# A change to a kernel

A Trainium2 kernel in raw Bass. Each change is traced through the code before it is run; then its result is given, and at the end why.

## The inputs

The reference program's inputs, by name, type and shape:

~~~text
L0_attn_x: float32 [1, 2048, 512]
L0_attn_ln1_g: float32 [512]
L0_attn_ln1_b: float32 [512]
L0_attn_ln2_g: float32 [512]
L0_attn_ln2_b: float32 [512]
L0_attn_tm_decay: float32 [512]
L0_attn_tm_first: float32 [512]
L0_attn_tm_mk: float32 [1, 1, 512]
L0_attn_tm_mv: float32 [1, 1, 512]
L0_attn_tm_mr: float32 [1, 1, 512]
L0_attn_Wk: float32 [512, 512]
L0_attn_Wv: float32 [512, 512]
L0_attn_Wr: float32 [512, 512]
L0_attn_Wo: float32 [512, 512]
L0_attn_cm_mk: float32 [1, 1, 512]
L0_attn_cm_mr: float32 [1, 1, 512]
L0_attn_Wkey: float32 [2048, 512]
L0_attn_Wval: float32 [512, 2048]
L0_attn_Wcr: float32 [512, 512]
L0_ffn_w_gate_up: float32 [4096, 512]
L0_ffn_w_down: float32 [512, 2048]
~~~

## The kernel

This version passes the check below. Parts that the changes do not touch are left out, as marked.

~~~python
from contextlib import ExitStack
import concourse.bass as bass
from concourse import mybir
ALU = mybir.AluOpType
ACT = mybir.ActivationFunctionType
F32 = mybir.dt.float32
F32R = mybir.dt.float32r
P = 128
H = 512
INNER = 2048
TOKENS = 2048
KT = H // P
BT = 512
BLOCKS = TOKENS // BT
SUBS = BT // P
EPS = 1e-5
# ... lines 17 to 32 left out
PAIRS = BLOCKS // 2
KEY_UNITS = INNER // (2 * P)
GATE_UNITS = INNER // P
KEYS = PAIRS * KEY_UNITS
UNITS = KEYS + PAIRS * GATE_UNITS
FIRST = (0, KEY_UNITS, KEYS, KEYS + GATE_UNITS)
# ... lines 39 to 45 stand in the diff
A11, A12, A22, S1, S2, S3, S4 = range(SEVEN)
B11, B21, B22, T4, T1, T2, T3 = range(SEVEN)
MADE_ORDER = (B11, T3, T2, B21, T1, T4, B22)
def stage_of(u):
    return max(n for n in range(STAGE_COUNT) if FIRST[n] <= u)
def stage_start(u):
    return u in FIRST
def is_key(u):
    return u < KEYS
def chunk_of(u):
# ... lines 56 to 67 stand in the diff
    g, b = divmod(h, 2)
# ... lines 69 to 77 stand in the diff
    x_blocks = x.rearrange("o (b s p) h -> (o b) p s h", p=P, s=SUBS)
    out_blocks = out.rearrange("o (b s p) h -> (o b) p s h", p=P, s=SUBS)
    with ExitStack() as ctx:
        def sb(name, shape, dt=F32):
            return ctx.enter_context(nc.sbuf_tensor(name, shape, dt))
        def sem(name):
            return ctx.enter_context(nc.semaphore(name))
        ident = sb("ident", [P, P])
# ... lines 86 to 88 left out
        moments = sb("moments", [P, SUBS, 6])
        stats1 = sb("stats1", [P, BLOCKS, SUBS, 2])
        stats2 = sb("stats2", [P, SUBS, 2])
        var_eps = sb("var_eps", [P, 2, SUBS])
        rstd1 = sb("rstd1", [P, BLOCKS, 2, SUBS])
        rstd2 = sb("rstd2", [P, SUBS])
        minus_half = sb("minus_half", [P, 2, SUBS])
        TILE = 4 * BT
        AT_OPERAND = 0
        AT_WEIGHTS = AT_OPERAND + BLOCKS * KT * 2 * TILE
        AT_FEAT = AT_WEIGHTS + 16 * 2 * TILE
        AT_RESID = AT_FEAT + 4 * KT * BLOCKS * (1 + BT)
# ... lines 101 to 106 left out
        def at(name, offset, shape, dt=F32):
            return nc.alloc_sbuf_tensor_at(name, shape, dt, offset=base + offset)
        operand = at("operand", AT_OPERAND, [P, BLOCKS, KT, 2, BT], F32R)
        weights = at("weights", AT_WEIGHTS, [P, 16, 2, 512], F32R)
        feat = at("feat", AT_FEAT, [P, KT, BLOCKS, 1 + BT])
        resid = at("resid", AT_RESID, [P, BLOCKS, SUBS, H])
        made = at("made", AT_MADE, [P, RING, BT])
        staging = at("staging", AT_STAGING, [P, STAGES, 512])
        e2 = at("e2", AT_E2, [P, BT])
        ROW = 2 * TILE
        LEFT = 2 * SEVEN * HALF * 4
        combo = at("combo", AT_OPERAND, [P, SEVEN, 2, 2, BT], F32R)
        raw = [at("raw0", AT_OPERAND + SEVEN * 4 * TILE, [P, KT, BT]),
               at("raw1", AT_WEIGHTS + 12 * ROW, [P, KT, BT])]
# ... lines 121 to 131 stand in the diff
        bank = [ctx.enter_context(nc.psum_tensor(f"bank{i}", [P, 512], F32)) for i in range(8)]
        A, B = bank[:4], bank[4:]
# ... lines 134 to 139 stand in the diff
            return early(item) if item < EARLY else staging[:, item % STAGES, :]
        def token_tile(b, s):
            return feat[:, s, b, 1:1 + BT]
        def place(kind, b, k, part):
            if kind == "cr" and b == BLOCKS - 1:
                return last_cr[:, k, part, :]
            if kind == "cr":
                return weights[:, (ROW_K, ROW_V)[b % 2] + k, part, :]
            return operand[:, slot_of(kind, b), k, part, :]
        def combined(c, k):
            return {B11: raw[0][:, k, :], T2: raw[0][:, k, :], B21: raw[0][:, k + 2, :], T4: raw[0][:, k + 2, :],
                    T1: raw[1][:, k, :], B22: raw[1][:, k + 2, :], T3: extra[:, k, :]}[c]
        def made_at(n):
            return made[:, n % RING, :]
# ... lines 154 to 159 left out
        x1_kept = [sem(f"x1_kept{b}") for b in range(BLOCKS)]
        gate_kept = [sem(f"gate_kept{b}") for b in range(BLOCKS)]
# ... lines 162 to 165 left out
        ln_moments, ln_stats, ln_var = sem("ln_moments"), sem("ln_stats"), sem("ln_var")
        ln_rstd, half_set = sem("ln_rstd"), sem("half_set")
# ... lines 168 to 174 left out
        g_e2, g_done = sem("g_e2"), sem("g_done")
        xn_ready, o_psum, x1_ready = sem("xn_ready"), sem("o_psum"), sem("x1_ready")
        z2_ready, t2_psum, h2_ready = sem("z2_ready"), sem("t2_psum"), sem("h2_ready")
# ... lines 178 to 183 stand in the diff
        p1, p2, p3, p4, p5, p6, p7 = (sem(f"product{n}") for n in range(1, 8))
        x_copied, seventh_copied = sem("x_copied"), sem("seventh_copied")
        z_seeded, v_summed = sem("z_seeded"), sem("v_summed")
        silu_done, gated = sem("silu_done"), sem("gated")
# ... lines 188 to 194 stand in the diff
        def silu_by(u, n):
            return (4 * u if is_key(u) else 4 * KEYS + 2 * (u - KEYS)) + n + 1
        KEY_TILES = ((0, 0), (0, 1), (1, 1), (1, 0))
        block = ctx.enter_context(nc.Block())
        @block.sync
        def _(sp):
            def load(item, source):
                if item >= EARLY + STAGES:
                    sp.wait_ge(item_done, item - STAGES + 1)
                sp.dma_start(staging[:, item % STAGES, :], source).then_inc(staged[item % STAGES], 16)
            def load_early(items):
                for item in items:
                    sp.dma_start(early(item), wts[item]).then_inc(early_loaded[item], 16)
            def load_x_again(b):
                sp.wait_ge(op_made, operand_at("v", b) + KT)
                sp.dma_start(feat[:, :, b, 1:1 + BT], x_blocks[b]).then_inc(x_again[b], 16)
            def keep_x1(b):
                sp.wait_ge(x_onto[b], 16)
                sp.dma_start(kept_x1[b], resid[:, b]).then_inc(x1_kept[b], 16)
            def keep_gate(b):
                sp.wait_ge(sr_ready, SUBS * (b + 1))
                sp.dma_start(kept_gate[b], feat[:, :, b % 2, 1:1 + BT]).then_inc(gate_kept[b], 16)
            def load_quart(u):
# ... lines 218 to 227 stand in the diff
                        sp.wait_ge(cr_psum, SUBS * BLOCKS)
                    else:
                        sp.wait_ge(right_lo, t - 1)
                    n = t % (2 * KEY_UNITS) if t < 2 * KEYS else 2 * KEY_UNITS + (t - 2 * KEYS) % GATE_UNITS
                    sp.dma_start(tall_staged[t % 2][:], tall[n]).then_inc(tall_loaded[t % 2], 16)
# ... lines 233 to 245 stand in the diff
            sp.dma_start(ident[:], identity).then_inc(ident_loaded, 16)
            load_early(range(ITEM_R, ITEM_K))
            sp.dma_start(resid[:, 1], x_blocks[1]).then_inc(x_loaded[0], 16)
            load_early(range(ITEM_K, ITEM_V))
            for b in range(2, BLOCKS):
                sp.dma_start(resid[:, b], x_blocks[b]).then_inc(x_loaded[b - 1], 16)
# ... lines 252 to 263 left out
            keep_gate(1)
            keep_x1(3)
            keep_gate(2)
# ... lines 267 to 289 stand in the diff
            def three_passes(acc, left, right, first, last):
                pe.matmul(acc, left(0), right(0), start=first, stop=False)
                pe.matmul(acc, left(0), right(1), start=False, stop=False)
                return pe.matmul(acc, left(1), right(0), start=False, stop=last)
            def product(acc, u, a, c, fresh):
                if stage_start(u):
                    pe.wait_ge(combo_lo, 2 * (SEVEN * stage_of(u) + MADE_ORDER.index(c) + 1))
                wts_of = left[u % 2]
                for k in range(2):
                    hi, lo = (wts_of[:, part, a, k * P:(k + 1) * P] for part in range(2))
                    pe.matmul(acc[:], hi, combo[:, c, k, 0, :], start=fresh and k == 0, stop=False, skip_group_check=True)
                    pe.matmul(acc[:], hi, combo[:, c, k, 1, :], start=False, stop=False, skip_group_check=True)
                    mm = pe.matmul(acc[:], lo, combo[:, c, k, 0, :], start=False, stop=k == 1, skip_group_check=True)
                return mm
            def features(kind, b, item, row, banks, done, bank_free, by_operand, between=None):
                def weight(j, k, part):
                    return weights[:, row + k, part, j * P:(j + 1) * P]
                if by_operand:
                    for k in range(KT):
# ... lines 309 to 316 left out
                        for j in range(KT):
                            mm = pe.matmul(banks[j][:], weight(j, k, 0), place(kind, b, k, 1), start=False,
# ... lines 319 to 323 left out
                else:
                    for j in range(KT):
                        bank_free(j)
                        for k in range(KT):
# ... lines 328 to 330 left out
                            mm = three_passes(banks[j][:], lambda p: weight(j, k, p),
                                              lambda p: place(kind, b, k, p), k == 0, k == KT - 1)
                        mm.then_inc(done, 1)
            def tokens(kind, b, item, row, done, bank_free):
                for s in range(SUBS):
                    bank_free(s)
                    for k in range(KT):
# ... lines 338 to 340 left out
                        mm = three_passes(B[s][:], lambda p: place(kind, b, k, p)[:, s * P:(s + 1) * P],
                                          lambda p: weights[:, row + k, p, :], k == 0, k == KT - 1)
                    mm.then_inc(done, 1)
            def transposes(source, banks, done, bank_free):
                for k in range(KT):
                    bank_free(k)
                    for s in range(SUBS):
                        mm = pe.transpose(banks[k][:, s * P:(s + 1) * P], source(s)[:, k * P:(k + 1) * P], ident[:])
                    mm.then_inc(done, 1)
            def first_norm1():
                for s in range(SUBS):
                    pe.wait_ge(z1_ready, s + 1)
                    for k in range(KT):
                        mm = pe.transpose(A[k][:, s * P:(s + 1) * P], resid[:, 0, s, k * P:(k + 1) * P], ident[:])
# ... lines 355 to 384 left out
            def norm2(b):
# ... lines 386 to 391 left out
                transposes(lambda s: token_tile(b, s), A, t2_psum, bank_free)
            def channel_receptance(b):
                def bank_free(s):
                    if b:
                        pe.wait_ge(sr_ready, SUBS * (b - 1) + s + 1)
# ... lines 397 to 405 stand in the diff
                after = [j for j in range(BLOCKS) if NORM3_AFTER[j] <= n < NORM3_AFTER[j] + SUBS]
                if after:
                    pe.wait_ge(t3_kept, SUBS * after[0] + s + 1)
                elif n >= SUBS:
                    pe.wait_ge(added, n - SUBS + 1)
# ... lines 411 to 417 stand in the diff
                for s in range(SUBS):
# ... lines 419 to 439 stand in the diff
                    pe.wait_ge(silu_done, silu_by(u - 1, 2))
                else:
                    pe.wait_ge(gated, 2 * (u - KEYS))
                product(V, u, S3, T3, True).then_inc(p7, 1)
                some(0)
                pe.wait_ge(x_copied, u + 1)
                product(Y, u, S2, T2, False).then_inc(p6, 1)
                product(X, u, A12, B21, False).then_inc(p2, 1)
                some(1)
                pe.wait_ge(z_seeded, u + 1)
                product(Y, u, S1, T1, False).then_inc(p5, 1)
# ... lines 451 to 453 left out
                product(Y, u, S4, B22, False).then_inc(p3, 1)
# ... lines 455 to 477 left out
            norm2(3)
            channel_receptance(2)
# ... lines 480 to 488 stand in the diff
                act.wait_ge(staged[parity], 8 * (item - parity) + (16 - 8 * EARLY))
                act.activation(weights[:, row, 0, :], staging[:, parity, :], ACT.Copy).then_inc(w_hi, 1)
            def early_hi(item, row):
                for k in range(KT):
                    act.wait_ge(early_loaded[item + k], 16)
                    act.activation(weights[:, row + k, 0, :], early(item + k), ACT.Copy).then_inc(w_hi, 1)
# ... lines 495 to 497 left out
            def operand_hi(kind, b, k):
                n = operand_at(kind, b) + k
                act.wait_ge(op_made, n + 1)
                act.activation(place(kind, b, k, 0), made[:, n % RING, :], ACT.Copy).then_inc(op_hi, 1)
# ... lines 502 to 560 left out
            def rest_of_ck(b):
# ... lines 562 to 566 left out
                else:
                    act.wait_ge(combo_lo, 2 * SEVEN)
                for k in range(KT):
                    act.activation(raw[b % 2][:, k, :], feat[:, k, b, 0:BT], ACT.Copy,
                                   scale=rest[:, MIXES["ck"], k:k + 1]).then_inc(ck_rest, 1)
            def channel_receptance(b):
# ... lines 573 to 576 left out
                else:
                    act.wait_ge(gate_kept[b - 2], 16)
                for s in range(SUBS):
                    act.wait_ge(cr_psum, SUBS * b + s + 1)
# ... lines 581 to 594 stand in the diff
                    g, i = t // 2, t % 2
                    act.wait_ge(tall_loaded[i], 16 * (g + 1))
                    if g >= 2:
                        act.wait_ge(out_psum, 2 * SUBS * (g - 1))
                    else:
                        act.wait_ge(cr_psum, SUBS * BLOCKS)
                    act.activation(right[:, g % 2, i, 0, :], tall_staged[i][:], ACT.Copy).then_inc(right_hi, 1)
            def combo_hi_of(stage, c):
                if stage:
                    act.wait_ge(used[c], FIRST[stage])
                else:
                    act.wait_ge(o_psum, SUBS * BLOCKS)
                if c in (T1, T2, T3, T4):
                    act.wait_ge(t_made, 8 * stage + 2 * ((T3, T1, T2, T4).index(c) + 1))
                elif stage < 2:
                    act.wait_ge(ck_made, 2 * KT * (stage + 1))
                else:
                    act.wait_ge(t3_kept, 2 * SUBS * (stage - 1))
# ... lines 613 to 621 stand in the diff
                if u:
                    act.wait_ge(inner_lo, tile - RING + 1)
                else:
                    act.wait_ge(op_lo, OPERANDS)
                act.activation(made_at(tile), source[:], ACT.Silu).then_inc(silu_done, 1)
                if u == 0 and n == 0:
                    act.wait_ge(ck_made, KT * BLOCKS)
                    act.wait_ge(gate_kept[BLOCKS - 2], 16)
                    act.wait_ge(gate_kept[BLOCKS - 1], 16)
                act.wait_ge(silu_done, tile + 1)
                inner_hi_tile(tile, 2 * u + b, i)
            def gate_tile(u, b, source):
                tile = 4 * KEYS + 2 * (u - KEYS) + b
                act.wait_ge(inner_lo, tile - RING + 1)
                act.activation(made_at(tile), source[:], ACT.Silu).then_inc(silu_done, 1)
            def gated_hi(u):
                for b in range(2):
                    n = 2 * (u - KEYS) + b
# ... lines 640 to 648 stand in the diff
                after = stage_of(u + 1) if u + 1 < UNITS and stage_start(u + 1) else None
                act.wait_ge(p1, u + 1)
                if u:
                    act.wait_ge(silu_done, silu_by(u - 1, 3 if is_key(u - 1) else 1))
                else:
                    act.wait_ge(sr_ready, SUBS * BLOCKS)
                act.activation(Y[:], X[:], ACT.Copy).then_inc(x_copied, 1)
                if after is not None:
                    combo_hi_of(after, B11)
# ... lines 658 to 660 left out
                act.activation(seventh[:], V[:], ACT.Copy).then_inc(seventh_copied, 1)
                if u == 0:
                    rest_of_ck(2)
                if u > KEYS:
# ... lines 665 to 684 stand in the diff
                if is_key(u):
                    act.wait_ge(p4, u + 1)
# ... lines 687 to 689 left out
                act.wait_ge(p3, u + 1)
                if is_key(u):
# ... lines 692 to 756 left out
        def _(dve):
# ... lines 758 to 784 left out
            def norm_stats(n, tile_of, stats, again=False):
                for s in range(SUBS):
                    dve.bn_stats(moments[:, s, :], tile_of(s)).then_inc(ln_moments, 1)
                for s in range(SUBS):
                    dve.wait_ge(ln_moments, SUBS * n + s + 1)
                    dve.bn_aggr(stats[:, s, :], moments[:, s, :]).then_inc(ln_stats, 1)
                dve.wait_ge(ln_stats, SUBS * (n + 1))
                if again:
                    var_of_both(stats[:, :, 1], slice(None), ln_var)
                else:
                    dve.tensor_scalar(var_eps[:, 0], stats[:, :, 1], EPS, None, ALU.add).then_inc(ln_var, 1)
# ... lines 796 to 869 left out
            def norm2(b):
                dve.wait_ge(ln_rstd, BLOCKS + b)
                for s in range(SUBS):
                    dve.tensor_scalar(token_tile(b, s), resid[:, b, s, :], stats2[:, s, 0:1], rstd2[:, s:s + 1],
                                      ALU.subtract, ALU.mult).then_inc(z2_ready, 1)
            def mix_cr(b):
                n = operand_at("cr", b)
                for k in range(KT):
                    dve.wait_ge(cr_rest, KT * b + k + 1)
                    tile = made[:, (n + k) % RING, :]
                    dve.scalar_tensor_tensor(out=tile, in0=feat[:, k, b, 1:1 + BT],
                                             scalar=vec[:, 5 + MIXES["cr"], k:k + 1], in1=tile,
                                             op0=ALU.mult, op1=ALU.add).then_inc(op_made, 1)
            def mix_ck(b):
                for k in range(KT):
                    dve.wait_ge(ck_rest, KT * b + k + 1)
                    tile = raw[b % 2][:, k, :]
                    dve.scalar_tensor_tensor(out=tile, in0=feat[:, k, b, 1:1 + BT],
# ... lines 888 to 899 stand in the diff
                    dve.wait_ge(item_done, ITEMS)
                if stage < 2:
                    dve.wait_ge(ck_made, 2 * KT * (stage + 1))
                else:
                    dve.wait_ge(t3_kept, 2 * SUBS * (stage - 1))
                for k in range(2):
                    dve.tensor_tensor(combined(T3, k), raw[1][:, k + 2, :], raw[1][:, k, :],
                                      ALU.subtract).then_inc(t_made, 1)
                for k in range(2):
                    dve.tensor_tensor(raw[1][:, k, :], raw[1][:, k, :], raw[0][:, k, :],
                                      ALU.subtract).then_inc(t_made, 1)
            def combo_lo_of(stage, c):
                for k in range(2):
                    dve.wait_ge(combo_hi, 2 * (SEVEN * stage + MADE_ORDER.index(c)) + k + 1)
                    dve.tensor_tensor(combo[:, c, k, 1, :], combined(c, k), combo[:, c, k, 0, :].bitcast(F32),
                                      ALU.subtract).then_inc(combo_lo, 1)
            def make_t2(stage):
                dve.wait_ge(combo_lo, 2 * (SEVEN * stage + MADE_ORDER.index(B11) + 1))
                dve.wait_ge(t_made, 8 * stage + 4)
                for k in range(2):
                    dve.tensor_tensor(raw[0][:, k, :], raw[1][:, k + 2, :], raw[1][:, k, :],
                                      ALU.subtract).then_inc(t_made, 1)
            def make_t4(stage):
                dve.wait_ge(combo_lo, 2 * (SEVEN * stage + MADE_ORDER.index(B21) + 1))
                dve.wait_ge(t_made, 8 * stage + 6)
# ... lines 925 to 932 stand in the diff
                    dve.wait_ge(x1_kept[b], 16)
# ... lines 934 to 955 stand in the diff
                if u == 0:
                    dve.wait_ge(sr_ready, SUBS * BLOCKS)
                elif is_key(u - 1):
                    dve.wait_ge(silu_done, silu_by(u - 1, 1))
                dve.tensor_tensor(Z[:], Y[:], seventh[:], ALU.add).then_inc(z_seeded, 1)
            def sum_v(u):
                dve.wait_ge(p5, u + 1)
                dve.tensor_tensor(V[:], Y[:], seventh[:], ALU.add).then_inc(v_summed, 1)
            def gate(u, b):
                n = 2 * (u - KEYS) + b
# ... lines 966 to 969 left out
                    dve.wait_ge(v_summed, u + 1)
                tile = made_at(4 * KEYS + n)
# ... lines 972 to 1021 stand in the diff
            first_norm1()
            constants()
# ... lines 1024 to 1074 left out
            combo_lo_of(0, B11)
            make_t2(0)
            combo_lo_of(0, T3)
            edge(3, h2_ready)
            mix_cr(3)
            combo_lo_of(0, T2)
            combo_lo_of(0, B21)
            make_t4(0)
            combo_lo_of(0, T1)
            combo_lo_of(0, T4)
# ... lines 1085 to 1093 stand in the diff
                pool.tensor_tensor(weights[:, row, 1, :], raw, weights[:, row, 0, :].bitcast(F32),
                                   ALU.subtract).then_inc(item_done, 1)
            def matrix_lo(item, row, rows=range(KT)):
# ... lines 1097 to 1099 left out
            def x_added(b):
                pool.wait_ge(z2_ready, SUBS * (b + 1))
                pool.dma_start(resid[:, b], x_blocks[b], accum_op=ALU.add).then_inc(x_onto[b], 16)
            def operand_lo(kind, b, tiles=range(KT)):
                n = operand_at(kind, b)
                for k in tiles:
                    pool.wait_ge(op_hi, n + k + 1)
                    pool.tensor_tensor(place(kind, b, k, 1), made[:, (n + k) % RING, :],
                                       place(kind, b, k, 0).bitcast(F32), ALU.subtract).then_inc(op_lo, 1)
            def first_norm1():
                for s in range(SUBS):
                    pool.wait_ge(first_var, 2 * (s + 1))
                    pool.tensor_tensor(rstd1[:, 0, :, s], var_eps[:, :, s], minus_half[:, :, s],
                                       ALU.pow).then_inc(first_rstd, 1)
            def norm1(b):
                pool.wait_ge(ln_var, 2 * b)
                pool.tensor_tensor(rstd1[:, b], var_eps[:], minus_half[:], ALU.pow).then_inc(ln_rstd, 1)
            def norm(n):
# ... lines 1118 to 1127 stand in the diff
                    pool.wait_ge(right_hi, t + 1)
                    pool.tensor_tensor(right[:, g % 2, i, 1, :], tall_staged[i][:],
                                       right[:, g % 2, i, 0, :].bitcast(F32), ALU.subtract).then_inc(right_lo, 1)
            def inner_lo_tile(n, h, i):
                pool.wait_ge(inner_hi, n + 1)
                pool.tensor_tensor(inner[:, h % 3, i, 1, :], made_at(n), inner[:, h % 3, i, 0, :].bitcast(F32),
                                   ALU.subtract).then_inc(inner_lo, 1)
            def gated_lo(u):
                for b in range(2):
                    inner_lo_tile(4 * KEYS + 2 * (u - KEYS) + b, 2 * chunk_of(u) + b, u % 2)
# ... lines 1138 to 1150 stand in the diff
                        inner_lo_tile(4 * u + n, 2 * u + KEY_TILES[n][0], KEY_TILES[n][1])
            pool.memset(minus_half[:], -0.5).then_inc(half_set, 1)
# ... lines 1153 to 1195 left out
def kernel(**inputs):
# ... lines 1197 to 1206 left out
    pieces = []
# ... lines 1208 to 1211 left out
    wide = [quarters(w_key[n * HALF:n * HALF + P], w_key[n * HALF + P:(n + 1) * HALF]) for n in range(KEY_UNITS)]
# ... lines 1213 to 1230 left out
~~~

## The check

Each version is built for the chip and then run in the instruction-level simulator with its race detector on. The run must end, and the outputs must be finite and agree with the reference within bounds. A version can fail by a data race, a semaphore race, a deadlock, NaN or inf, wrong values, a read of memory that it has not written, or a refusal by the build. The simulator fills memory that was never written with NaN and refuses most reads of bytes that still belong to an earlier tile. The race detector takes semaphore waits and drains, with what follows from them, as order. Queue order serves between TensorE's matmuls and transposes, except in the row-tile case below; on another engine it does not order a compute instruction's write after an earlier compute instruction's read, whatever the distance. It also counts as data races, when nothing orders them, two engines on one PSUM bank and 32-partition quadrant, reads included; two matmuls from different row tiles of one tiling mode into one bank and quadrant; and two Pool instructions in which different Q7 cores both read or both write the same 16 partitions, the cores being counted from each operand's start partition. A wait on an engine's compute instruction covers its earlier compute instructions. Most reads of SBUF or PSUM bytes last written under another tensor's name are refused, padding included.

## Change 1, to the kernel above

~~~diff
--- before.py
+++ after.py
@@ -39,7 +39,6 @@
 STAGE_COUNT = len(FIRST)
 CHUNKS = 2 * KEYS
 HALVES = 2 * CHUNKS
-TAIL = (HALVES - 2, HALVES - 1)
 SEVEN = 7
 HALF = 2 * P
 QUARTERS = 4
@@ -56,12 +55,18 @@
     return u if u < KEYS else KEYS + (u - KEYS) // 2
 def pair_of_chunk(g):
     return (g // KEY_UNITS) % 2 if g < KEYS else (g - KEYS) // KEY_UNITS
-def halves_in(u):
-    if u == 0:
-        return ()
+LAG = SUBS // 2
+def tiles_until(u):
     if u < KEYS:
-        return (2 * (u - 1), 2 * (u - 1) + 1)
-    return (u + KEYS - 2,)
+        return 2 * SUBS * u
+    return SUBS * (u + KEYS - 1) - LAG
+def tiles_in(u, slot):
+    first, last = (tiles_until(u - 1), tiles_until(u)) if u else (0, 0)
+    if u == KEYS:
+        return (first + slot // 2,) if slot % 2 == 0 else ()
+    share = (last - first) // 4
+    return tuple(range(first + share * slot, first + share * (slot + 1)))
+TILES = SUBS * HALVES
 def block_of_half(h):
     return 2 * pair_of_chunk(h // 2) + h % 2
 def inner_tiles_by(h):
@@ -69,9 +74,20 @@
     if g < KEYS:
         return 4 * g + 2 * b + 2
     return 4 * KEYS + 4 * (g - KEYS) + 2 + b + 1
-FIN_UNIT = (KEY_UNITS + 1, KEY_UNITS + 4, KEYS + 1, KEYS + 5)
-NORM3_UNIT = tuple(u + 2 for u in FIN_UNIT)
-NORM3_AFTER = tuple(SUBS * (halves_in(u)[-1] + 1) for u in NORM3_UNIT)
+FIN_UNIT = (KEY_UNITS + 1, KEY_UNITS + 3, KEYS + 3, KEYS + 7)
+NORM3_UNIT = tuple(u + 3 for u in FIN_UNIT)
+NORM3_AFTER = tuple(tiles_until(u) for u in NORM3_UNIT)
+SUMS_UNIT = (None, 4, KEYS - 1, FIRST[3] - 4)
+FRESH = tuple(u for u in range(UNITS) if stage_of(u) % 2 == 0)
+def is_fresh(u):
+    return stage_of(u) % 2 == 0
+def fresh_until(u):
+    return len([f for f in FRESH if f < u])
+def weights_of(u):
+    return u % KEY_UNITS if is_key(u) else KEY_UNITS + (u - KEYS) % GATE_UNITS
+def same_parity(us, u):
+    return len([f for f in us if f <= u and f % 2 == u % 2])
+CACHED = tuple(u for u in range(UNITS) if not is_fresh(u))
 VECTORS = ["ln1_g", "ln1_b", "ln2_g", "ln2_b", "tm_first", "tm_mr", "tm_mk", "tm_mv", "cm_mr", "cm_mk"]
 MIXES = {"r": 0, "k": 1, "v": 2, "cr": 3, "ck": 4}
 def build(nc, x, wts, wide, tall, vectors, identity, out):
@@ -121,11 +137,13 @@
         quart = at("quart", AT_WEIGHTS + 14 * ROW, [P, 2 * QUARTERS, HALF])
         left = [at("left0", AT_WEIGHTS + 8 * ROW, [P, 2, SEVEN, HALF], F32R),
                 at("left1", AT_WEIGHTS, [P, 2, SEVEN, HALF], F32R)]
+        left_back = [at("left_back0", AT_WEIGHTS + 8 * ROW, [P, 2, SEVEN, HALF]),
+                     at("left_back1", AT_WEIGHTS, [P, 2, SEVEN, HALF])]
         tall_staged = [at("tall_staged0", AT_WEIGHTS + 8 * ROW + LEFT, [P, H]),
                        at("tall_staged1", AT_WEIGHTS + LEFT, [P, H])]
         right = at("right", AT_WEIGHTS + 4 * ROW, [P, 2, 2, 2, H], F32R)
-        inner = at("inner", AT_FEAT, [P, 3, 2, 2, BT], F32R)
-        fin = at("fin", AT_FEAT + 12 * TILE, [P, SUBS, H])
+        inner = at("inner", AT_FEAT, [P, 4, 2, 2, BT], F32R)
+        fin = raw
         last_cr = at("last_cr", AT_RESID, [P, KT, 2, BT], F32R)
         extra = staging
         seventh = e2
@@ -134,6 +152,8 @@
         X, Y, V, Z = B
         kept = nc.dram_tensor("kept", (2, BLOCKS, P, SUBS, H), F32, kind="Internal").ap()
         kept_gate, kept_x1 = kept[0], kept[1]
+        kept_left = nc.dram_tensor("kept_left", (KEY_UNITS + GATE_UNITS, P, 2, SEVEN, HALF), F32,
+                                   kind="Internal").ap()
         def early(item):
             return feat[:, item % KT, 2 + item // KT, 1:1 + BT]
         def landing(item):
@@ -178,6 +198,8 @@
         cr_psum, sr_ready = sem("cr_psum"), sem("sr_ready")
         quart_loaded, sums_done = sem("quart_loaded"), sem("sums_done")
         left_hi, left_lo = sem("left_hi"), sem("left_lo")
+        left_kept = [sem(f"left_kept{n}") for n in range(2)]
+        left_loaded = [[sem(f"left_loaded{n}_{part}") for part in range(2)] for n in range(2)]
         tall_loaded = [sem(f"tall_loaded{n}") for n in range(2)]
         right_hi, right_lo = sem("right_hi"), sem("right_lo")
         t_made, combo_hi, combo_lo = sem("t_made"), sem("combo_hi"), sem("combo_lo")
@@ -188,7 +210,7 @@
         inner_hi, inner_lo = sem("inner_hi"), sem("inner_lo")
         out_psum, added = sem("out_psum"), sem("added")
         fin_loaded = [sem(f"fin_loaded{n}") for n in range(2)]
-        x2_gated, x2_made = sem("x2_gated"), sem("x2_made")
+        x2_gated, x2_made, x2_moments = sem("x2_gated"), sem("x2_made"), sem("x2_moments")
         z3_ready, t3_psum, t3_kept = sem("z3_ready"), sem("t3_psum"), sem("t3_kept")
         out_stored = sem("out_stored")
         used = {B11: p1, T3: p7, T2: p6, B21: p2, T1: p5, T4: p4, B22: p3}
@@ -218,10 +240,19 @@
                 if u == 0:
                     sp.wait_ge(o_psum, SUBS * BLOCKS)
                 else:
-                    sp.wait_ge(left_lo, 2 * u)
-                    sp.wait_ge(left_hi, 2 * u)
-                n = u % KEY_UNITS if is_key(u) else KEY_UNITS + (u - KEYS) % GATE_UNITS
-                sp.dma_start(quart[:, 0:QUARTERS, :], wide[n]).then_inc(quart_loaded, 16)
+                    sp.wait_ge(left_lo, 2 * fresh_until(u))
+                    sp.wait_ge(left_hi, 2 * fresh_until(u))
+                sp.dma_start(quart[:, 0:QUARTERS, :], wide[weights_of(u)]).then_inc(quart_loaded, 16)
+            def keep_left(u):
+                sp.wait_ge(left_lo, 2 * (fresh_until(u) + 1))
+                sp.dma_start(kept_left[weights_of(u)], left[u % 2][:].bitcast(F32)).then_inc(left_kept[u % 2], 16)
+            def load_left(u):
+                if u - 2 in FRESH:
+                    sp.wait_ge(left_kept[u % 2], 16 * same_parity(FRESH, u))
+                sp.wait_ge(p3, u - 1)
+                for part, a in ((0, slice(0, 3)), (1, slice(3, SEVEN))):
+                    sp.dma_start(left_back[u % 2][:, :, a, :],
+                                 kept_left[weights_of(u)][:, :, a, :]).then_inc(left_loaded[u % 2][part], 16)
             def load_tall(u):
                 for t in (2 * u, 2 * u + 1) if is_key(u) else (KEYS + u,):
                     if t < 2:
@@ -233,13 +264,10 @@
             def load_fin(j, s):
                 if s >= 2:
                     sp.wait_ge(x2_made, SUBS * j + s - 1)
-                elif j:
-                    sp.wait_ge(t3_psum, SUBS * j)
-                else:
-                    sp.wait_ge(x1_kept[0], 16)
-                    sp.wait_ge(gate_kept[BLOCKS - 1], 16)
-                sp.dma_start(fin[:, 2 * (s % 2), :], kept_gate[j][:, s, :]).then_inc(fin_loaded[s % 2], 16)
-                sp.dma_start(fin[:, 2 * (s % 2) + 1, :], kept_x1[j][:, s, :]).then_inc(fin_loaded[s % 2], 16)
+                else:
+                    sp.wait_ge(combo_lo, 2 * SEVEN * (2 + j // 2))
+                sp.dma_start(fin[j % 2][:, 2 * (s % 2), :], kept_gate[j][:, s, :]).then_inc(fin_loaded[s % 2], 16)
+                sp.dma_start(fin[j % 2][:, 2 * (s % 2) + 1, :], kept_x1[j][:, s, :]).then_inc(fin_loaded[s % 2], 16)
             for n in range(SUBS):
                 sp.dma_start(resid[:, 0, n], x_blocks[0][:, n, :]).then_inc(x_first[n], 16)
             sp.dma_start(vec[:], vectors).then_inc(vec_loaded, 16)
@@ -267,23 +295,31 @@
             load_quart(1)
             keep_gate(3)
             load_tall(0)
+            keep_left(0)
             for u in range(1, UNITS):
                 load_tall(u)
-                if u + 1 < UNITS:
+                if u + 1 in FRESH:
                     load_quart(u + 1)
+                if u + 1 in CACHED:
+                    load_left(u + 1)
+                if u in FRESH:
+                    keep_left(u)
                 for j in range(BLOCKS):
+                    if u == FIN_UNIT[j] - 1:
+                        load_fin(j, 0)
+                        load_fin(j, 1)
                     if u == FIN_UNIT[j]:
-                        for s in range(SUBS):
-                            load_fin(j, s)
+                        load_fin(j, 2)
+                        load_fin(j, 3)
                 if u == FIRST[3] + 4:
                     for b in range(2):
                         sp.wait_ge(added, SUBS * (2 * (KEYS + KEY_UNITS)))
                         sp.dma_start(out_blocks[b], resid[:, b]).then_inc(out_stored, 16)
-            for h in TAIL:
-                for s in range(SUBS):
-                    sp.wait_ge(added, SUBS * h + s + 1)
-                    sp.dma_start(out_blocks[block_of_half(h)][:, s, :],
-                                 resid[:, block_of_half(h), s]).then_inc(out_stored, 16)
+            for n in range(TILES - 2 * SUBS, TILES):
+                h, s = divmod(n, SUBS)
+                sp.wait_ge(added, n + 1)
+                sp.dma_start(out_blocks[block_of_half(h)][:, s, :],
+                             resid[:, block_of_half(h), s]).then_inc(out_stored, 16)
             sp.wait_ge(out_stored, 16 * (2 + 2 * SUBS))
         @block.tensor
         def _(pe):
@@ -397,9 +433,9 @@
                     else:
                         pe.wait_ge(x1_ready, SUBS * (BLOCKS - 1) + s + 1)
                 tokens("cr", b, ITEM_CR, ROW_CR, cr_psum, bank_free)
-            def out_half(h, s):
+            def out_tile(n):
+                h, s = divmod(n, SUBS)
                 g = h // 2
-                n = SUBS * h + s
                 if s == 0:
                     pe.wait_ge(inner_lo, inner_tiles_by(h))
                     pe.wait_ge(right_lo, 2 * g + 2)
@@ -411,7 +447,7 @@
                 else:
                     pe.wait_ge(h2_ready, KT * BLOCKS)
                 for i in range(2):
-                    mm = three_passes(A[s][:], lambda p: inner[:, h % 3, i, p, s * P:(s + 1) * P],
+                    mm = three_passes(A[s][:], lambda p: inner[:, h % 4, i, p, s * P:(s + 1) * P],
                                       lambda p: right[:, g % 2, i, p, :], i == 0, i == 1)
                 mm.then_inc(out_psum, 1)
             def norm3(j):
@@ -419,21 +455,24 @@
                     pe.wait_ge(z3_ready, SUBS * j + s + 1)
                     pe.wait_ge(added, NORM3_AFTER[j] - SUBS + s + 1)
                     for k in range(KT):
-                        mm = pe.transpose(A[s][:, k * P:(k + 1) * P], fin[:, s, k * P:(k + 1) * P], ident[:])
+                        mm = pe.transpose(A[s][:, k * P:(k + 1) * P], fin[j % 2][:, s, k * P:(k + 1) * P], ident[:])
                     mm.then_inc(t3_psum, 1)
             def unit(u):
-                pieces = [(h, s) for h in halves_in(u) for s in range(SUBS)]
-                share = len(pieces) // 4
-                def some(n):
-                    for h, s in pieces[share * n:share * (n + 1)]:
-                        out_half(h, s)
-                pe.wait_ge(left_lo, 2 * u + 1)
+                def some(slot):
+                    for n in tiles_in(u, slot):
+                        out_tile(n)
+                def left_there(part):
+                    if u in FRESH:
+                        pe.wait_ge(left_lo, 2 * fresh_until(u) + part + 1)
+                    else:
+                        pe.wait_ge(left_loaded[u % 2][part], 16 * same_parity(CACHED, u))
+                left_there(0)
                 if u:
                     pe.wait_ge(silu_done, silu_by(u - 1, 0))
                 else:
                     pe.wait_ge(sr_ready, SUBS * (BLOCKS - 1) + 1)
                 product(X, u, A11, B11, True).then_inc(p1, 1)
-                pe.wait_ge(left_lo, 2 * u + 2)
+                left_there(1)
                 if u == 0:
                     pe.wait_ge(sr_ready, SUBS * (BLOCKS - 1) + 3)
                 elif is_key(u - 1):
@@ -480,9 +519,8 @@
             channel_receptance(3)
             for u in range(UNITS):
                 unit(u)
-            for h in TAIL:
-                for s in range(SUBS):
-                    out_half(h, s)
+            for n in range(tiles_until(UNITS - 1), TILES):
+                out_tile(n)
         @block.scalar
         def _(act):
             def weight_hi(item, row, parity):
@@ -581,14 +619,16 @@
                     act.activation(token_tile(b % 2, s), B[s][:], ACT.Sigmoid).then_inc(sr_ready, 1)
             def unit_left_hi(u, part):
                 if part == 0:
-                    act.wait_ge(quart_loaded, 16 * (u + 1))
+                    act.wait_ge(quart_loaded, 16 * (fresh_until(u) + 1))
                     if u >= 2:
                         act.wait_ge(p3, u - 1)
                     else:
                         act.wait_ge(cr_psum, SUBS * (BLOCKS if u else 2))
+                    if u - 2 in FRESH:
+                        act.wait_ge(left_kept[u % 2], 16 * same_parity(FRESH, u - 2))
                     act.activation(left[u % 2][:, 0, 0:3, :], quart[:, 1:4, :], ACT.Copy).then_inc(left_hi, 1)
                 else:
-                    act.wait_ge(sums_done, 4 * (u + 1))
+                    act.wait_ge(sums_done, 4 * (fresh_until(u) + 1))
                     act.activation(left[u % 2][:, 0, 3:7, :], quart[:, 4:8, :], ACT.Copy).then_inc(left_hi, 1)
             def unit_right_hi(u):
                 for t in (2 * u, 2 * u + 1) if is_key(u) else (KEYS + u,):
@@ -613,9 +653,9 @@
                 for k in range(2):
                     act.activation(combo[:, c, k, 0, :], combined(c, k), ACT.Copy).then_inc(combo_hi, 1)
             def inner_hi_tile(n, h, i):
-                if h >= 3:
-                    act.wait_ge(out_psum, SUBS * (h - 2))
-                act.activation(inner[:, h % 3, i, 0, :], made_at(n), ACT.Copy).then_inc(inner_hi, 1)
+                if h >= 4:
+                    act.wait_ge(out_psum, SUBS * (h - 3))
+                act.activation(inner[:, h % 4, i, 0, :], made_at(n), ACT.Copy).then_inc(inner_hi, 1)
             def key_tile(u, n, source):
                 tile = 4 * u + n
                 b, i = KEY_TILES[n]
@@ -640,9 +680,8 @@
                     act.wait_ge(gated, n + 1)
                     inner_hi_tile(4 * KEYS + n, 2 * chunk_of(u) + b, u % 2)
             def norm3(j):
-                act.wait_ge(combo_lo, 2 * SEVEN * (2 + j // 2))
+                act.wait_ge(t3_psum, SUBS * (j + 1))
                 for s in range(SUBS):
-                    act.wait_ge(t3_psum, SUBS * j + s + 1)
                     act.activation(raw[j % 2][:, :, s * P:(s + 1) * P], A[s][:].rearrange("p (k t) -> p k t", k=KT),
                                    ACT.Copy).then_inc(t3_kept, 1)
             def unit(u):
@@ -665,20 +704,22 @@
                     gated_hi(u - 1)
                 if after is not None:
                     combo_hi_of(after, T3)
-                if u + 1 < UNITS:
+                if u + 1 in FRESH:
                     unit_left_hi(u + 1, 0)
-                unit_right_hi(u)
+                if is_key(u):
+                    unit_right_hi(u)
                 if after is not None:
                     combo_hi_of(after, T2)
                 if u == 0:
                     rest_of_ck(3)
-                if u + 1 < UNITS:
+                if u + 1 in FRESH:
                     unit_left_hi(u + 1, 1)
                 act.wait_ge(p2, u + 1)
                 if is_key(u):
                     key_tile(u, 0, X)
                 else:
                     gate_tile(u, 0, X)
+                    unit_right_hi(u)
                 if after is not None:
                     combo_hi_of(after, B21)
                     combo_hi_of(after, T1)
@@ -888,12 +929,13 @@
                                              scalar=vec[:, 5 + MIXES["ck"], k:k + 1], in1=tile,
                                              op0=ALU.mult, op1=ALU.add).then_inc(ck_made, 1)
             def sums(u):
-                dve.wait_ge(quart_loaded, 16 * (u + 1))
+                done = 4 * fresh_until(u)
+                dve.wait_ge(quart_loaded, 16 * (fresh_until(u) + 1))
                 dve.tensor_tensor(quart[:, 4, :], quart[:, 0, :], quart[:, 3, :], ALU.add).then_inc(sums_done, 1)
                 dve.tensor_tensor(quart[:, 6, :], quart[:, 1, :], quart[:, 0, :], ALU.subtract).then_inc(sums_done, 1)
-                dve.wait_ge(sums_done, 4 * u + 1)
+                dve.wait_ge(sums_done, done + 1)
                 dve.tensor_tensor(quart[:, 5, :], quart[:, 4, :], quart[:, 1, :], ALU.subtract).then_inc(sums_done, 1)
-                dve.wait_ge(sums_done, 4 * u + 3)
+                dve.wait_ge(sums_done, done + 3)
                 dve.tensor_tensor(quart[:, 7, :], quart[:, 2, :], quart[:, 5, :], ALU.subtract).then_inc(sums_done, 1)
             def right_sums(stage):
                 if stage == 0:
@@ -925,8 +967,9 @@
                 for k in range(2):
                     dve.tensor_tensor(raw[0][:, k + 2, :], raw[0][:, k + 2, :], raw[0][:, k, :],
                                       ALU.subtract).then_inc(t_made, 1)
-            def accumulate(h, s):
-                n, b = SUBS * h + s, block_of_half(h)
+            def accumulate(n):
+                h, s = divmod(n, SUBS)
+                b = block_of_half(h)
                 dve.wait_ge(out_psum, n + 1)
                 tile = resid[:, b, s, :]
                 if h // 2 in FIRST[:2]:
@@ -934,22 +977,39 @@
                     dve.tensor_copy(tile, A[s][:]).then_inc(added, 1)
                 else:
                     dve.tensor_tensor(tile, A[s][:], tile, ALU.add).then_inc(added, 1)
-            def make_x2(j, tiles):
-                for s in tiles:
-                    tile = resid[:, j, s, :]
-                    dve.wait_ge(fin_loaded[s % 2], 32 * (2 * j + s // 2 + 1))
-                    dve.wait_ge(added, SUBS * (2 * KEY_UNITS * (j // 2 + 1) - 2 + j % 2) + s + 1)
-                    dve.tensor_tensor(tile, tile, fin[:, 2 * (s % 2), :], ALU.mult).then_inc(x2_gated, 1)
-                    dve.wait_ge(x2_gated, SUBS * j + s + 1)
-                    dve.tensor_tensor(tile, tile, fin[:, 2 * (s % 2) + 1, :], ALU.add).then_inc(x2_made, 1)
-            def norm3_stats(j):
+            def make_x2(j, s):
+                tile = resid[:, j, s, :]
+                dve.wait_ge(fin_loaded[s % 2], 32 * (2 * j + s // 2 + 1))
+                dve.wait_ge(added, SUBS * (2 * KEY_UNITS * (j // 2 + 1) - 2 + j % 2) + s + 1)
+                dve.tensor_tensor(tile, tile, fin[j % 2][:, 2 * (s % 2), :], ALU.mult).then_inc(x2_gated, 1)
+                dve.wait_ge(x2_gated, SUBS * j + s + 1)
+                dve.tensor_tensor(tile, tile, fin[j % 2][:, 2 * (s % 2) + 1, :], ALU.add).then_inc(x2_made, 1)
+            def x2_sums(j, s):
+                dve.wait_ge(x2_made, SUBS * j + s + 1)
+                dve.bn_stats(moments[:, s, :], resid[:, j, s, :]).then_inc(x2_moments, 1)
+            def x2_stats(j):
+                for s in range(SUBS):
+                    dve.wait_ge(x2_moments, SUBS * j + s + 1)
+                    dve.bn_aggr(stats2[:, s, :], moments[:, s, :]).then_inc(ln_stats, 1)
+                dve.wait_ge(ln_stats, SUBS * (2 * BLOCKS + j + 1))
+                dve.tensor_scalar(var_eps[:, 0], stats2[:, :, 1], EPS, None, ALU.add).then_inc(ln_var, 1)
+            def norm3(j, s):
+                dve.wait_ge(ln_rstd, 2 * BLOCKS + j)
                 dve.wait_ge(x2_made, SUBS * (j + 1))
-                norm_stats(2 * BLOCKS + j, lambda s: resid[:, j, s, :], stats2)
-            def norm3(j):
-                dve.wait_ge(ln_rstd, 2 * BLOCKS + j)
-                for s in range(SUBS):
-                    dve.tensor_scalar(fin[:, s, :], resid[:, j, s, :], stats2[:, s, 0:1], rstd2[:, s:s + 1],
-                                      ALU.subtract, ALU.mult).then_inc(z3_ready, 1)
+                dve.tensor_scalar(fin[j % 2][:, s, :], resid[:, j, s, :], stats2[:, s, 0:1], rstd2[:, s:s + 1],
+                                  ALU.subtract, ALU.mult).then_inc(z3_ready, 1)
+            def last_norm(u, slot):
+                for j in range(BLOCKS):
+                    piece = 2 * (u - FIN_UNIT[j]) + slot
+                    if 0 <= piece < SUBS:
+                        make_x2(j, piece)
+                    if 0 < piece <= SUBS:
+                        x2_sums(j, piece - 1)
+                    if piece == SUBS:
+                        x2_stats(j)
+                    if SUBS < piece <= SUBS + 2:
+                        norm3(j, 2 * (piece - SUBS - 1))
+                        norm3(j, 2 * (piece - SUBS - 1) + 1)
             def seed(u):
                 dve.wait_ge(p6, u + 1)
                 dve.wait_ge(seventh_copied, u + 1)
@@ -972,50 +1032,43 @@
                 dve.tensor_tensor(tile, (Z, V)[b][:], tile, ALU.mult).then_inc(gated, 1)
             def unit(u):
                 after = stage_of(u + 1) if u + 1 < UNITS and stage_start(u + 1) else None
-                pieces = [(h, s) for h in halves_in(u) for s in range(SUBS)]
-                share = len(pieces) // 4
-                def some(n):
-                    for h, s in pieces[share * n:share * (n + 1)]:
-                        accumulate(h, s)
-                if after is not None:
-                    right_sums(after)
+                def some(slot):
+                    for n in tiles_in(u, slot):
+                        accumulate(n)
                 some(0)
+                if u == SUMS_UNIT[2]:
+                    right_sums(2)
                 if after is not None:
                     combo_lo_of(after, B11)
-                    make_t2(after)
                 seed(u)
                 if u == 0:
                     mix_ck(2)
-                if u + 1 < UNITS:
+                if u + 1 in FRESH:
                     sums(u + 1)
                 if after is not None:
-                    combo_lo_of(after, T3)
-                for j in range(BLOCKS):
-                    if u == FIN_UNIT[j]:
-                        make_x2(j, (0, 1))
-                    if u == FIN_UNIT[j] + 1:
-                        norm3_stats(j)
+                    make_t2(after)
+                last_norm(u, 0)
                 some(1)
                 if after is not None:
-                    combo_lo_of(after, T2)
+                    combo_lo_of(after, T3)
                 sum_v(u)
                 if u == 0:
                     mix_ck(3)
+                for stage in (1, 3):
+                    if u == SUMS_UNIT[stage]:
+                        right_sums(stage)
                 some(2)
-                for j in range(BLOCKS):
-                    if u == FIN_UNIT[j]:
-                        make_x2(j, (2, 3))
-                    if u == FIN_UNIT[j] + 1:
-                        norm3(j)
+                last_norm(u, 1)
                 if after is not None:
+                    combo_lo_of(after, T2)
                     combo_lo_of(after, B21)
                     make_t4(after)
-                    combo_lo_of(after, T1)
                 if not is_key(u):
                     gate(u, 0)
                     gate(u, 1)
                 some(3)
                 if after is not None:
+                    combo_lo_of(after, T1)
                     combo_lo_of(after, T4)
                     combo_lo_of(after, B22)
             first_token()
@@ -1085,9 +1138,8 @@
             combo_lo_of(0, B22)
             for u in range(UNITS):
                 unit(u)
-            for h in TAIL:
-                for s in range(SUBS):
-                    accumulate(h, s)
+            for n in range(tiles_until(UNITS - 1), TILES):
+                accumulate(n)
         @block.gpsimd
         def _(pool):
             def weight_lo(row, raw):
@@ -1118,10 +1170,12 @@
                 pool.wait_ge(ln_var, BLOCKS + n - 1)
                 pool.tensor_tensor(rstd2[:], var_eps[:, 0], minus_half[:, 0], ALU.pow).then_inc(ln_rstd, 1)
             def unit_left_lo(u, part):
-                pool.wait_ge(left_hi, 2 * u + part + 1)
-                a, q = ((slice(0, 3), slice(1, 4)), (slice(3, 7), slice(4, 8)))[part]
-                pool.tensor_tensor(left[u % 2][:, 1, a, :], quart[:, q, :], left[u % 2][:, 0, a, :].bitcast(F32),
-                                   ALU.subtract).then_inc(left_lo, 1)
+                pool.wait_ge(left_hi, 2 * fresh_until(u) + part + 1)
+                for a in ((0, 1), (2,)) if part == 0 else ((3, 4), (5, 6)):
+                    n = len(a)
+                    lo = pool.tensor_tensor(left[u % 2][:, 1, a[0]:a[0] + n, :], quart[:, a[0] + 1:a[0] + 1 + n, :],
+                                            left[u % 2][:, 0, a[0]:a[0] + n, :].bitcast(F32), ALU.subtract)
+                lo.then_inc(left_lo, 1)
             def unit_right_lo(u):
                 for t in (2 * u, 2 * u + 1) if is_key(u) else (KEYS + u,):
                     g, i = t // 2, t % 2
@@ -1138,13 +1192,16 @@
             def unit(u):
                 if u > KEYS:
                     gated_lo(u - 1)
-                if u + 1 < UNITS:
+                if u + 1 in FRESH:
                     unit_left_lo(u + 1, 0)
-                unit_right_lo(u)
-                if u + 1 < UNITS:
+                if is_key(u):
+                    unit_right_lo(u)
+                if u + 1 in FRESH:
                     unit_left_lo(u + 1, 1)
+                if not is_key(u):
+                    unit_right_lo(u)
                 for j in range(BLOCKS):
-                    if u == FIN_UNIT[j] + 1:
+                    if u == FIN_UNIT[j] + 2:
                         norm(2 * BLOCKS + j)
                 if is_key(u):
                     for n in range(4):
~~~

### Trace

1. Hunks in order, with H=512, KT=4, BLOCKS=4, SUBS=4, KEY_UNITS=8, GATE_UNITS=16, KEYS=16, UNITS=48, FIRST=(0,8,16,32), HALVES=64.
 - Constants: TAIL goes; `tiles_until`, `tiles_in`, TILES=256 replace `halves_in`; FIN_UNIT=(9,11,19,23), NORM3_UNIT=(12,14,22,26), new NORM3_AFTER, SUMS_UNIT, FRESH and CACHED.
 - Memory: `left_back0/1` at the addresses of `left0/1`; `inner` has 4 slots; `fin` becomes `raw`; DRAM `kept_left`.
 - Semaphores: `left_kept`, `left_loaded`, `x2_moments`.
 - SP: `keep_left`, `load_left`, fewer `load_quart`, `load_fin` spread over two units, tail stores by tile.
 - PE: `out_tile`, `inner[h % 4]`, `norm3` reads `fin[j % 2]`, `left_there`.
 - ACT: left parts only for fresh units, `inner` reuse at 4, `norm3` waits for all four transposes, right parts moved.
 - DVE: `sums` counted by fresh units, `right_sums` at units 4, 15, 28, x2 and norm 3 in pieces, combinations moved.
 - Pool: `unit_left_lo` split in two, right parts moved, norm at FIN_UNIT+2.

2. Tile counts. `tiles_until(1)`=8, (15)=120, (16)=4*31-2=122, (17)=126, (47)=246. Unit 1 does 0..7, two per slot. Unit 16 does 120 and 121 through slots 0 and 2. Unit 17 does 122..125, one per slot. The tail does 246..255. No tile is lost or doubled, and PE and DVE use the same function. FRESH is 0..7 and 16..31, CACHED is 8..15 and 32..47.

3. `inner` with four slots takes 4*2*2*512*4 = 32768 bytes. `feat` takes 4*4*4*513 = 32832, so the new slot lies inside it. Slot 3 starts at 24576, in the k=2 and k=3 slabs. The first write to `inner` still follows the waits on `ck_made` and `gate_kept`, which close the earlier users of all slabs. Reuse: half 4 waits `out_psum` ≥ 4*(4-3)=4, the tiles of half 0. This closes.

4. Saving the weights. `keep_left(0)` waits `left_lo` ≥ 2, and unit 2's ACT write waits `left_kept[0]` ≥ 16*`same_parity(FRESH, 0)` = 16. Could the split Pool pair leave its first half uncovered? `lo.then_inc(left_lo, 1)` sits on the second, and the check says that a wait on an engine's compute instruction covers its earlier compute ones. Both start at partition 0, so each Q7 core keeps its own 16 partitions. Unit 18 waits 16*5=80 (units 0, 2, 4, 6, 16), which matches. The DMA reads `left[u % 2][:].bitcast(F32)`, the name under which ACT and Pool wrote it.

5. Restoring the weights, first trip u=8, which SP issues in its iteration 7. `u - 2`=6 is fresh, so it waits `left_kept[0]` ≥ 16*4=64, then `p3` ≥ 7. The two DMAs write `left_back[u % 2][:, :, a, :]`, planes 0..2 and then 3..6, each raising its own semaphore. PE waits `left_loaded[0][0]` ≥ 16*`same_parity(CACHED, 8)`=16. Timing and amounts are right: the full 16 means all data has landed, as the Trainium skill's DMA page states.

6. Under which name does PE read those bytes? `product` has `wts_of = left[u % 2]` and `wts_of[:, part, a, k * P:(k + 1) * P]`, and no hunk alters it. `left0` and `left_back0` are two separate `at(...)` allocations, both at AT_WEIGHTS + 8*ROW, both [P, 2, SEVEN, HALF]. The last writer of the bytes before unit 8's first product is the DMA, under `left_back0`. Does anything write them again as `left0`? ACT calls `unit_left_hi` only for `u + 1 in FRESH`, and Pool likewise, so for unit 8 neither does. The check refuses most reads of bytes last written under another tensor's name. Every run that gets to unit 8 meets this at `product(X, u, A11, B11, True)`. The storage reuse in `fin = raw`, `extra = staging`, `seventh = e2` keeps one handle and so one name; `left_back` does not.

7. Can the run stop before unit 8? `load_quart(u + 1)` waits for counts that units up to u supply: for u+1=2 these are 4 and 4. `right_sums(1)` at unit 4 waits `ck_made` ≥ 16; `mix_ck(2)` and `mix_ck(3)` ran in unit 0, and their `ck_rest` comes behind ACT's `combo_lo` ≥ 14. So stage 0's reads of `raw` and `extra` are finished and ordered. In unit 7 ACT and DVE both take B11, T3, T2, B21, T1, T4 and B22 in that order; `make_t2(1)` needs `t_made` ≥ 12, supplied at unit 4. No cycle shows in the printed lines.

8. `load_fin`. SP issues (0,0) and (0,1) in iteration 8 after `combo_lo` ≥ 28, then (0,2) and (0,3) in iteration 9. It issues (1,0) in iteration 10, whose only new guards are `combo_lo` ≥ 28, `p3` ≥ 10 from `load_left(11)`, and the tall waits. DVE waits `fin_loaded[0]` ≥ 64 for (0,2) in unit 10's slot 0. Is (1,0) held behind that wait? `p3` ≥ 10 covers PE only to the end of unit 9, and `x2_made` ≥ 2 for (0,3) is unit 9's work. The 64 can therefore be filled partly by (1,0)'s engines, the case the Trainium skill's DMA page warns of. This is a semaphore race, but from about unit 10.

9. Norm 3 against the output banks. For j=0, NORM3_AFTER=96: tiles 92..95 sit on banks 0..3 and the waits are 93..96, which match. For j=2, NORM3_AFTER=`tiles_until(22)`=146, and tiles 142..145 sit on banks 2, 3, 0, 1. PE `norm3(2)` waits `added` ≥ 142+s+1: 143 for bank 0, whose last tile 144 needs 145; 144 for bank 1, whose last tile 145 needs 146.

10. Does another wait cover bank 1? `z3_ready` for s=1 is raised by DVE in unit 21. Tile 145 is accumulated in unit 22's `some(3)`, after both gates, so `gated` does not cover it either. The line that calls PE's `norm3` is left out, but the call has to come before tile 146, since that tile waits `t3_kept`, and `z_seeded` of unit 23 comes later still. So a transpose into A[1] is unordered with DVE's read of A[1]. This is a data race, at about unit 22.

11. Weighing. Three faults stand. The read of `left0` after a write as `left_back0` is met at unit 8, on every schedule. The `fin_loaded` overlap comes near unit 10 and the misaligned bank wait near unit 22. Nothing printed fails earlier, so the forecast is a refused read of bytes belonging to another tensor, with the two races behind it.

Verdict before the run: it reads memory that it has not written, or goes out of bounds (chance of passing: 4 in 100).

### Result

The version failed with a data race.

~~~text
RaceCondition: Single-core race (core 0)
WRITE(inner_67) without proper synchronization with prior op READ(inner_67) which is Pool instruction #145, but this WRITE is only synchronized with Pool instructions through #143.
Prior Instruction I-10883 :  PL TensorTensor wait:S[inner_hi]>=8 out=[dt.float32r@inner_67_set+512:[[8192, 128], [1, 512]]] in=[dt.float32@made_53_set+1536:[[2048, 128], [1, 512]], dt.float32@inner_67_set:[[8192, 128], [1, 512]]] op=AluOpType.subtract  update:S[inner_lo]++1
Current Instruction I-6934 : ACT Activation wait:S[out_psum]>=4 out=[dt.float32r@inner_67_set:[[8192, 128], [1, 512]]] in=[dt.float32@made_53_set:[[2048, 128], [1, 512]], 0, 1, 0] func=ActivationFunctionType.Copy  update:S[inner_hi]++1
~~~

## Why change 1 failed

Another version passed the same check. Against the failing version (the hunks that bear on the fault; 10 others are left out):

~~~diff
--- before.py
+++ after.py
@@ -1184,12 +1182,14 @@
                                        right[:, g % 2, i, 0, :].bitcast(F32), ALU.subtract).then_inc(right_lo, 1)
             def inner_lo_tile(n, h, i):
                 pool.wait_ge(inner_hi, n + 1)
-                pool.tensor_tensor(inner[:, h % 3, i, 1, :], made_at(n), inner[:, h % 3, i, 0, :].bitcast(F32),
+                pool.tensor_tensor(inner[:, h % 4, i, 1, :], made_at(n), inner[:, h % 4, i, 0, :].bitcast(F32),
                                    ALU.subtract).then_inc(inner_lo, 1)
             def gated_lo(u):
                 for b in range(2):
                     inner_lo_tile(4 * KEYS + 2 * (u - KEYS) + b, 2 * chunk_of(u) + b, u % 2)
             def unit(u):
+                if u + 1 in CACHED:
+                    load_left(u + 1)
                 if u > KEYS:
                     gated_lo(u - 1)
                 if u + 1 in FRESH:
~~~

Change 1 gives `inner` four slots and moves ACT's write and PE's read to `inner[:, h % 4, ...]`, but Pool's `inner_lo_tile` keeps `h % 3` in both its output and its input. Halves 0 to 2 agree. At unit 1, n=3, `KEY_TILES[3]`=(1, 0), so Pool handles tile 7 of half 3, i=0: it waits `inner_hi` ≥ 8 and works in slot 3 % 3 = 0, reading `inner` at +0 and writing at +512. That is I-10883.

ACT's tile 8, of half 4, i=0, writes slot 4 % 4 = 0 at +0, which is I-6934. Its `out_psum` ≥ 4 covers half 0's output tiles, the proper last users of slot 0. The ring wait `inner_lo` ≥ tile - RING + 1 does not reach tile 7. The message puts ACT's knowledge of Pool at #143 and the read at #145.

In the kernel before, ACT, PE and Pool all used `h % 3`, so ACT's wait for `out_psum` ≥ SUBS*(h - 2), which covers half h - 3, sufficed. The repair writes `inner[:, h % 4, i, 1, :]` and reads `inner[:, h % 4, i, 0, :]` in Pool. This cures the fault: Pool then touches slot 3.

A chip would be harmed even without the race, by the code alone. Half 0's high part is subtracted from half 3's tile in `made`, and the result is stored as a low part in slot 0, while PE reads a low part in slot 3 that nobody wrote as `inner`.

The trace in hindsight. Step 3 went wrong. It said "Reuse: half 4 waits `out_psum` ≥ 4*(4-3)=4, the tiles of half 0. This closes", having looked only at ACT's write. Step 1 noted `inner[h % 4]` for PE and the reuse at 4 for ACT, and nothing on `inner` for Pool. The third user stands in the printed kernel, `inner[:, h % 3, i, 1, :]` in `inner_lo_tile`, and no hunk of change 1 touches it. Half 3 would have shown slot 3 on ACT and PE against slot 0 on Pool.

Step 11's "Nothing printed fails earlier" is therefore false: half 4's first tile is in unit 2, before unit 8. Step 6's read of `left0` after a write as `left_back0` follows from the check's rule but was not run. "Every run that gets to unit 8" holds, though this run did not get there.

Steps 8 to 10 (`fin_loaded` filled by block 1's loads, and the misaligned `added` waits) recount correctly but were not run. The misalignment also holds for j=3, since `tiles_until(26)`=162, which no step said. The passing version passed the same check, so none of these three faults was reported in it; of the hunks that would remove them, only Pool's `load_left(u + 1)` call is printed.

To carry over. When a change alters a ring's depth, find every index and modulus of that buffer on every engine, unchanged lines included, and trace the first item whose slot differs between the old and new depth.
